# A change to a kernel

A Trainium2 kernel in raw Bass. Each change is traced through the code before it is run; then its result is given, and at the end why.

## The inputs

The reference program's inputs, by name, type and shape:

~~~text
L0_attn_x: float32 [16, 512, 256]
L0_attn_c_attn_w: float32 [768, 256]
L0_attn_c_attn_b: float32 [768]
L0_attn_q2l_w: float32 [32, 16]
L0_attn_q2l_b: float32 [32]
L0_attn_kv2l_w: float32 [32, 16]
L0_attn_kv2l_b: float32 [32]
L0_attn_l2o_w: float32 [16, 32]
L0_attn_l2o_b: float32 [16]
L0_attn_wqk_w: float32 [32, 32]
L0_attn_wqk_b: float32 [32]
L0_attn_cproj_w: float32 [256, 256]
L0_attn_cproj_b: float32 [256]
L0_ffn_wg: float32 [64, 256]
L0_ffn_shared_w1: float32 [1536, 256]
L0_ffn_shared_w2: float32 [256, 768]
L0_ffn_expert_w1: float32 [64, 1536, 256]
L0_ffn_expert_w2: float32 [64, 256, 768]
~~~

## The kernel

This version passes the check below. Parts that the changes do not touch are left out, as marked.

~~~python
from contextlib import ExitStack
import numpy as np
import concourse.bass as bass
from concourse import mybir
ALU = mybir.AluOpType
ACT = mybir.ActivationFunctionType
AX = mybir.AxisListType
F32 = mybir.dt.float32
BF16 = mybir.dt.bfloat16
I32 = mybir.dt.int32
P = 128
BATCH, SEQ, C = 16, 512, 256
TOK = BATCH * SEQ
CC = C // P
E, TOPK, CAP, F = 64, 8, 160, 768
FC = F // P
BLK = 512
TPB = BLK // P
NBLK = TOK // BLK
NT = TOK // P
ROW = C + E
GRP = 4
NG = E // GRP
TAIL = CAP - P
NH, HD, L = 16, 16, 32
EPS = 1e-5
FLT_EPS = float(np.finfo(np.float32).eps)
def need(eng, sem, value):
    if isinstance(value, int) and value <= 0:
        return
    eng.wait_ge(sem, value)
# ... lines 32 to 34 left out
    def step(self, instruction):
        instruction.then_inc(self.sem, 1)
        self.n += 1
# ... lines 38 to 49 left out
    for step in (lambda: dve.reciprocal(out[:], std[:]),
                 lambda: dve.tensor_tensor(tmp[:], out[:], out[:], ALU.mult),
                 lambda: dve.tensor_tensor(tmp[:], tmp[:], var[:], ALU.mult),
                 lambda: dve.tensor_scalar(tmp[:], tmp[:], -0.5, 1.5, ALU.mult, ALU.add),
                 lambda: dve.tensor_tensor(out[:], out[:], tmp[:], ALU.mult)):
        st.step(step())
        st.settle()
class Blk:
# ... lines 58 to 60 left out
    def plus(self, k):
        return Blk(self.pair, self.odd + k)
def pairs_loop(nc, eng, n_blocks, body, steps=None):
    body(Blk(0, 0), 2)
    start = steps.n if steps else 0
    body(Blk(0, 1), 2)
    per = 2 * (steps.n - start) if steps else 0
    turns = n_blocks // 2 - 2
    with eng.Fori(1, 1 + turns) as pair:
        if steps:
            steps.loop(pair - 1, per)
        body(Blk(pair, 0), 2)
        body(Blk(pair, 1), 2)
    if steps:
        steps.end_loop(turns)
    body(Blk(n_blocks // 2 - 1, 0), 1)
    body(Blk(n_blocks // 2 - 1, 1), 0)
def token_major(dram, i):
    return dram[bass.ds(i * BLK, BLK), :].rearrange("(t p) n -> p t n", p=P)
def ffn_dense(nc, tag, src, acc, xtab, cumtab, cend_dram, a):
    with ExitStack() as ctx:
        def sb(name, shape, dt=F32):
            return ctx.enter_context(nc.sbuf_tensor(f"{tag}_{name}", shape, dt))
        def sem(name):
            return nc.alloc_semaphore(f"{tag}_{name}")
        ident = sb("ident", [P, P])
        tri_f = sb("tri_f", [P, TPB, BLK])
        tri = sb("tri", [P, TPB, BLK], BF16)
# ... lines 89 to 94 left out
        xT = [sb(f"xT{b}", [P, CC, BLK]) for b in range(2)]
        hT = [sb(f"hT{b}", [P, FC, BLK]) for b in range(2)]
        silu = [sb(f"silu{b}", [P, BLK]) for b in range(2)]
        xout = [sb(f"xout{b}", [P, TPB, C]) for b in range(2)]
        gates_out = [sb(f"gates_out{b}", [P, TPB, E]) for b in range(2)]
        cum_sb = [sb(f"cum{b}", [E, BLK]) for b in range(2)]
# ... lines 101 to 125 left out
        def bank(name):
            return ctx.enter_context(nc.psum_tensor(f"{tag}_{name}", [P, 512], F32))
# ... lines 128 to 159 left out
        with nc.Block() as block:
            @block.sync
            def _(sp):
# ... lines 163 to 186 left out
                def turn(b, more):
                    need(sp, out_ready, 2 * (b.i - 1))
                    sp.dma_start(xres[b.odd][:], token_major(src, b.i)).then_inc(xres_in[b.odd], 16)
                    if more >= 2:
                        load_x(b.plus(2))
                        keep_xln(b.plus(2))
                    if more >= 1:
                        keep_route(b.plus(1))
# ... lines 195 to 202 left out
            def _(pool):
# ... lines 204 to 206 left out
            def _(pe):
# ... lines 208 to 216 left out
                def logits(b):
                    pe.wait_ge(xT_ready, b.i + 1)
                    for t in range(TPB):
                        for c in range(CC):
                            last = pe.matmul(side[0][:, t * E:(t + 1) * E], xT[b.odd][:, c, t * P:(t + 1) * P],
                                             wg_sb[:, c, :], start=(c == 0), stop=(c == CC - 1))
                    last.then_inc(logits_ready, 1)
                def ranks(b):
                    pe.wait_ge(route_ready, b.i + 1)
                    for t in range(TPB):
                        last = pe.matmul(side[1][0:E, t * P:BLK], mask[:, t, :], tri[:, t, t * P:BLK],
                                         start=(t == 0), stop=(t == TPB - 1), skip_group_check=True)
                    last.then_inc(cum_ready, 1)
                def up(b, f):
                    need(pe, h_ready, b.i * FC + f - 1)
                    for half, dst in ((0, up1[f % 2]), (1, up2[f % 2])):
                        for c in range(CC):
                            o = half * F + f * P
                            last = pe.matmul(dst[:], w1[:, c, o:o + P], xT[b.odd][:, c, :],
# ... lines 236 to 254 left out
                def turn(b, more):
                    if more:
                        turn_x(b.plus(1))
                    up(b, 0)
                    if more:
                        logits(b.plus(1))
                    for f in range(1, FC):
                        up(b, f)
                    if more:
                        ranks(b.plus(1))
# ... lines 265 to 267 left out
            def _(act):
# ... lines 269 to 271 left out
                def out_xT(b):
                    act.wait_ge(turned, b.i + 1)
                    act.activation(xT[b.odd][:, 0, :], side[0][:], ACT.Copy)
                    act.activation(xT[b.odd][:, 1, :], side[1][:], ACT.Copy).then_inc(xT_ready, 1)
# ... lines 276 to 286 left out
                def turn(b, more):
                    if more:
                        out_xT(b.plus(1))
                    silus(b, 0)
                    silus(b, 1)
                    if more:
                        exps(b.plus(1))
                    if more >= 2:
                        std_of(b.plus(2))
# ... lines 296 to 299 left out
            def _(dve):
# ... lines 301 to 361 left out
                def cum_out(b):
# ... lines 363 to 367 left out
                    st.step(dve.tensor_copy(carry[:], cum_sb[b.odd][:, BLK - 1:BLK]))
                    dve.tensor_copy(cend[:, bass.ds(b.i * TPB, TPB)],
                                    cum_sb[b.odd][:, P - 1:BLK:P]).then_inc(cum_read, 1)
# ... lines 371 to 392 left out
                def turn(b, more):
                    if more >= 2:
                        ln_stats(b.plus(2))
                    product(b, 0)
                    if more:
                        route_a(b.plus(1))
                    product(b, 1)
                    if more:
                        route_b(b.plus(1))
                    product(b, 2)
                    if more:
                        route_c(b.plus(1))
                    product(b, 3)
                    product(b, 4)
                    if more >= 2:
                        ln_apply(b.plus(2))
                    product(b, 5)
                    if more:
                        cum_out(b.plus(1))
                    out_sum(b)
                pairs_loop(nc, dve, NBLK, turn, st)
def ffn_routed(nc, tag, acc, xtab, cumtab, cend_dram, a):
# ... lines 415 to 417 left out
    with ExitStack() as ctx:
        def sb(name, shape, dt=F32):
            return ctx.enter_context(nc.sbuf_tensor(f"{tag}_{name}", shape, dt))
        def sem(name):
            return nc.alloc_semaphore(f"{tag}_{name}")
        def bank(name):
            return ctx.enter_context(nc.psum_tensor(f"{tag}_{name}", [P, 512], F32))
# ... lines 425 to 446 left out
        xT = sb("xT", [P, CC, GRP, CAP])
# ... lines 448 to 482 left out
        def groups_loop(eng, body, steps=None):
            start = steps.n if steps else 0
            body(0, 2)
            per = steps.n - start if steps else 0
            with eng.Fori(1, NG - 2) as g:
                if steps:
                    steps.loop(g - 1, per)
                body(g, 2)
            if steps:
                steps.end_loop(NG - 3)
            body(NG - 2, 1)
            body(NG - 1, 0)
        with nc.Block() as block:
            @block.sync
            def _(sp):
# ... lines 498 to 512 left out
            def _(pool):
# ... lines 514 to 558 left out
            def _(pe):
# ... lines 560 to 573 left out
                def up(g, k, s):
# ... lines 575 to 580 left out
                    for half, dst in ((0, up1[s]), (1, up2[s])):
                        for j in range(HF):
                            o = half * F + (s * HF + j) * P
                            for c in range(CC):
                                last = pe.matmul(dst[:, j * CAP:(j + 1) * CAP], w1[k][:, c, o:o + P],
                                                 xT[:, c, k, :], start=(c == 0), stop=(c == CC - 1))
# ... lines 587 to 623 left out
            def _(act):
                def out_xT(g):
                    act.wait_ge(turned, 2 * g + 1)
                    for c in range(CC):
                        last = act.activation(xT[:, c, :, 0:P], turn_x[c][:].rearrange("p (k n) -> p k n", k=GRP),
                                              ACT.Copy)
                    last.then_inc(xT_ready, 1)
                def out_xT_tail(g):
                    act.wait_ge(turned, 2 * g + 2)
                    for c in range(CC):
                        last = act.activation(xT[:, c, :, P:CAP],
# ... lines 635 to 664 left out
            def _(dve):
# ... lines 666 to 717 left out
                    x = g * GRP + k
                    dve.wait_ge(silu_ready, 2 * x + s + 1)
                    need(dve, down_ready, x - 1)
                    dve.tensor_tensor(hT[k % 2][:, s * HF:(s + 1) * HF, :],
                                      up1[s][:, 0:HF * CAP].rearrange("p (f n) -> p f n", f=HF),
                                      silu[s][:].rearrange("p (f n) -> p f n", f=HF), ALU.mult).then_inc(h_ready, 1)
                def weigh(g, k):
                    x = g * GRP + k
                    dve.wait_ge(back_ready, x + 1)
                    if k == 0:
                        dve.wait_ge(wy_ready, g + 1)
                    need(dve, y_added, 32 * (x - GRP + 1))
                    st.step(dve.tensor_scalar(y[:, k, :], back[:, 0:C], wy[:, k:k + 1], None, ALU.mult))
                    dve.tensor_scalar(yt[:, k, :], back[0:TAIL, C:2 * C], wyt[:, k:k + 1], None, ALU.mult)\
                       .then_inc(y_ready, 1)
                dve.wait_ge(const_in, 16 * N_CONST)
                tiles_of(0)
                tokens_of(0)
                x_indices(0)
                y_indices(0)
                tiles_of(1)
                tokens_of(1)
                gate_weights(0)
                def turn(g, more):
                    if more >= 1:
                        x_indices(g + 1)
                    product(g, 0, 0)
                    if more >= 2:
                        tiles_of(g + 2)
                    product(g, 0, 1)
                    for k in range(1, GRP):
                        product(g, k, 0)
                        product(g, k, 1)
                        weigh(g, k - 1)
                        if k == 2 and more >= 2:
                            tokens_of(g + 2)
                    weigh(g, GRP - 1)
                    if more >= 1:
                        y_indices(g + 1)
                        gate_weights(g + 1)
                groups_loop(dve, turn, st)
HC = NH // 4
STACK = 3 * L
SHIFT = STACK + 2
# ... lines 762 to 769 stand in the diff
         [("latq", 0), ("latq_s", 0), ("latk", 0), ("latk_s", 0)],
         [("qk", 0), ("latq", 1), ("latq_s", 1), ("max", 12)],
         [("latk", 1), ("latk_s", 1), ("max", 13)],
         [("qk", 1), ("latq", 2), ("latq_s", 2), ("max", 14)],
         [("latk", 2), ("latk_s", 2), ("max", 15)],
         [("qk", 2), ("max", 0), ("max", 1)],
         [("max", 2), ("max", 3)],
         [("max", 4)],
         [("max", 5)],
         [("max", 6), ("max", 7)],
# ... lines 780 to 785 stand in the diff
    scale = float(np.float32(L ** -0.5))
    FR = mybir.dt.float32r
    with ExitStack() as ctx:
        def sb(name, shape, dt=F32):
            return ctx.enter_context(nc.sbuf_tensor(f"{tag}_{name}", shape, dt))
        def sem(name):
            return nc.alloc_semaphore(f"{tag}_{name}")
        def bank(name):
            return ctx.enter_context(nc.psum_tensor(f"{tag}_{name}", [P, 512], F32))
        ident = sb("ident", [P, P])
        ident_b = sb("ident_b", [P, P], BF16)
        masks_f = sb("masks_f", [P, 2, P])
        masks = sb("masks", [P, 2, P], BF16)
        wqk_in = sb("wqk_in", [P, CC, 2 * C])
        latq_w = sb("latq_w", [P, 2, 2, P])
        latk_w = sb("latk_w", [P, 2, 2, P])
        qk_w = sb("qk_w", [P, P])
        cols = sb("cols", [P, 9])
        cos = sb("cos", [P, BLK])
        sin = sb("sin", [P, BLK])
        kv8 = sb("kv8", [L, P])
        l2o8 = sb("l2o8", [L, P])
        bmask = sb("bmask", [P, P])
        wv = sb("wv", [P, 2, C])
        bv = sb("bv", [P, 2])
        kvb = sb("kvb", [L, 1])
        l2ob = sb("l2ob", [P, C])
        at8 = sb("at8", [P, P])
        wvp = sb("wvp", [P, CC, C])
        bvb = sb("bvb", [P, 2, P])
        kvbb = sb("kvbb", [L, P])
        vbias = sb("vbias", [P, C])
        wp = sb("wp", [P, CC, C])
        pbias = sb("pbias", [P, C])
        xin = sb("xin", [P, TPB, C])
        xres = sb("xres", [P, TPB, C])
        xln = sb("xln", [P, TPB, C])
        xT = sb("xT", [P, CC, BLK])
        qT = sb("qT", [P, CC, BLK])
        kT = sb("kT", [P, CC, BLK])
        rot1 = sb("rot1", [P, BLK])
        rot2 = sb("rot2", [P, BLK])
        rotq = sb("rotq", [P, BLK])
        rotk = sb("rotk", [P, BLK])
        K_HI, K_LO, Q_HI, Q_LO = range(4)
        parts = [sb(f"parts{b}", [P, 4, BLK], FR) for b in range(2)]
        stacks = sb("stacks", [SHIFT, NH - 4, 2, BLK], FR)
        stacks3 = [sb(f"stacks3_{b}", [SHIFT, 4, 2, BLK], FR) for b in range(2)]
        v = sb("v", [P, TPB, NH, L])
        negmax = sb("negmax", [P, TPB, NH])
        m_hi = sb("m_hi", [NH, BLK], FR)
        m_lo = sb("m_lo", [NH, BLK], FR)
        PW = BLK + (BLK - P) + (BLK - 2 * P) + P
        PO = [0, BLK, BLK + BLK - P, PW - P]
        prob = [sb(f"prob{b}", [P, PW]) for b in range(2)]
        o_sb = sb("o", [P, HC, BLK])
        orec = sb("orec", [P, TPB, 4])
        ytok = sb("ytok", [P, TPB, C])
        yT = sb("yT", [P, CC, BLK])
# ... lines 845 to 851 left out
        unused = sb("unused", [P, 1])
        work = [bank(f"work{b}") for b in range(2)]
        smax = [bank(f"smax{b}") for b in range(2)]
        score = [bank(f"score{b}") for b in range(3)]
        obank = bank("obank")
        const_in = sem("const_in")
        set_up = sem("set_up")
        set_mm = sem("set_mm")
        x_in = sem("x_in")
        xres_in = sem("xres_in")
        stack_in = [sem(f"stack_in{c}") for c in range(HC)]
        shift_in = sem("shift_in")
        out_kept = sem("out_kept")
        vec = sem("vec")
        var_ready = sem("var_ready")
        std_ready = sem("std_ready")
        ln_ready = sem("ln_ready")
        front_ready = sem("front_ready")
        front_act = sem("front_act")
        front_dve = sem("front_dve")
        back_ready = sem("back_ready")
        back_act = sem("back_act")
        back_dve = sem("back_dve")
        split_ready = sem("split_ready")
        rotq_ready = sem("rotq_ready")
        smax_ready = sem("smax_ready")
        smax_read = sem("smax_read")
        neg_ready = sem("neg_ready")
        m_ready = sem("m_ready")
        score_ready = sem("score_ready")
        exp_ready = sem("exp_ready")
        pv_ready = sem("pv_ready")
        o_out = sem("o_out")
        xres_ready = sem("xres_ready")
        N_CONST = 17
        items = [x for slot in SLOTS for x in slot if x[0] != "max"]
        front = [x for x in items if x not in BACK]
        assert len(items) % 2 == 0 and [x for x in items if x in BACK] == BACK
        assert items[-2:] == front[-2:] and not any(name in BY_SCALAR for name, _ in items[-2:])
        NFA, NFD = read_before(front, len(front), True), read_before(front, len(front), False)
        NBA, NBD = read_before(BACK, len(BACK), True), read_before(BACK, len(BACK), False)
        def slot_items(k, with_front, with_back):
            return [x for x in SLOTS[k] if x[0] != "max" and (with_back if x in BACK else with_front)]
        def slot_heads(k):
# ... lines 896 to 901 stand in the diff
            else:
                eng.wait_ge(front_ready, len(front) * i + front.index(item) + 1)
        def taken_by(item):
            scalar = item[0] in BY_SCALAR
            if item in BACK:
                return (back_act, NBA, read_before(BACK, BACK.index(item) + 1, True)) if scalar else \
                       (back_dve, NBD, read_before(BACK, BACK.index(item) + 1, False))
            return (front_act, NFA, read_before(front, front.index(item) + 1, True)) if scalar else \
                   (front_dve, NFD, read_before(front, front.index(item) + 1, False))
        def wait_taken(eng, i, item):
            s, per, place = taken_by(item)
            eng.wait_ge(s, per * i + place)
        max_order = [h for slot in SLOTS for name, h in slot if name == "max"]
        MAX_AT = {h: n for n, h in enumerate(max_order)}
        def stacked(b, h):
            return stacks[:, h, :, :] if h < NH - 4 else stacks3[b.odd][:, h - (NH - 4), :, :]
        def turns_of(c):
            at = CHUNKS.index(c)
            return at % 2, CHUNKS[at - 2]
        with nc.Block() as block:
            @block.sync
            def _(sp):
                n = 0
                for dst_, s in ((ident, a["ident"]), (masks_f, a["masks"]), (wqk_in, a["wqkin"]),
                                (latq_w, a["latq"]), (latk_w, a["latk"]), (qk_w, a["qkw"]), (cols, a["cols"]),
                                (cos, a["cos"]), (sin, a["sin"]), (kv8, a["kv8"]), (l2o8, a["l2o8"]),
                                (bmask, a["bmask"]), (wv, a["wv"]), (bv, a["bv"]), (kvb, a["kvb"]),
                                (wp, a["wp"])):
                    sp.dma_start(dst_[:], s).then_inc(const_in, 16)
                    n += 1
                sp.dma_start(l2ob[:], a["l2ob"].unsqueeze(0).to_broadcast([P, C])).then_inc(const_in, 16)
                sp.dma_start(pbias[:], a["pbias"].unsqueeze(0).to_broadcast([P, C])).then_inc(const_in, 16)
                assert n + 2 == N_CONST + 1
                def load_x(i):
                    need(sp, ln_ready, i)
                    sp.dma_start(xin[:], token_major(src, i)).then_inc(x_in, 16)
                def stack(b, c):
                    own, _ = turns_of(c)
                    sp.wait_ge(split_ready, HC * b.i + CHUNKS.index(c) + 1)
                    need(sp, score_ready, 3 * (NH * (b.i - (2 if c == 3 else 1)) + 4 * c + 4))
                    for h in range(4):
                        rows = slice(L * h, L * (h + 1))
                        for r, (k_part, q_part) in enumerate(((K_HI, Q_HI), (K_LO, Q_HI), (K_HI, Q_LO))):
                            sp.dma_start(stacked(b, 4 * c + h)[L * r:L * (r + 1), :, :].bitcast(F32),
                                         parts[own][rows, k_part:q_part + 1:q_part - k_part, :].bitcast(F32))\
                                .then_inc(stack_in[c], 16)
                def shift(b):
                    sp.wait_ge(m_ready, b.i + 1)
                    for r, part in ((STACK, m_hi), (STACK + 1, m_lo)):
                        sp.dma_start(stacks[r:r + 1, :, 1, :].bitcast(F32), part[0:NH - 4, :].bitcast(F32))\
                            .then_inc(shift_in, 16)
                        sp.dma_start(stacks3[b.odd][r:r + 1, :, 1, :].bitcast(F32), part[NH - 4:NH, :].bitcast(F32))\
                            .then_inc(shift_in, 16)
                def keep_out(i):
                    sp.wait_ge(back_dve, NBD * (i + 1))
                    sp.dma_start(token_major(dst, i), xout[:]).then_inc(out_kept, 16)
                load_x(0)
                load_x(1)
                for c in CHUNKS:
                    stack(Blk(0, 0), c)
                shift(Blk(0, 0))
                def turn(b, more):
                    i = b.i
                    if more >= 2:
                        load_x(i + 2)
                    if more:
                        stack(b.plus(1), CHUNKS[0])
                    if not isinstance(i, int) or i > 0:
                        keep_out(i - 1)
                    sp.dma_start(xres[:], token_major(src, i)).then_inc(xres_in, 16)
                    if more:
                        for c in CHUNKS[1:]:
                            stack(b.plus(1), c)
                        shift(b.plus(1))
                pairs_loop(nc, sp, BATCH, turn)
                keep_out(BATCH - 1)
                sp.wait_ge(out_kept, 16 * BATCH)
            @block.tensor
# ... lines 980 to 989 stand in the diff
                    return bank_of(item)
                def front_item(i, item, with_back):
                    name, c = item
                    if name == "xT" and c == 0:
                        pe.wait_ge(ln_ready, i + 1)
                    if (name, c) == ("q", 0):
                        wait_taken(pe, i, ("xT", CC - 1))
                    if (name, c) == ("latq", CHUNKS[0]):
                        wait_taken(pe, i, ("q", CC - 1))
                    if (name, c) == ("latk", CHUNKS[0]):
                        wait_taken(pe, i, ("k", CC - 1))
                    if name == "qk":
                        pe.wait_ge(rotq_ready, HC * i + CHUNKS.index(c) + 1)
                    w = to_bank(i, item, True, with_back)
                    if name == "xT":
                        for t in range(TPB):
                            last = pe.transpose(w[:, t * P:(t + 1) * P], xln[:, t, c * P:(c + 1) * P], ident[:])
                    elif name in ("q", "k"):
                        o = (C if name == "k" else 0) + c * P
                        for h in range(CC):
                            last = pe.matmul(w[:], wqk_in[:, h, o:o + P], xT[:, h, :],
                                             start=(h == 0), stop=(h == CC - 1))
                    elif name == "v":
                        for t in range(2):
                            tok = (2 * c + t) * P
                            for h in range(CC):
                                last = pe.matmul(w[:, t * C:(t + 1) * C], xT[:, h, tok:tok + P], wvp[:, h, :],
                                                 start=(h == 0), stop=(h == CC - 1))
                    elif name == "qk":
                        last = pe.matmul(w[:], qk_w[:], rotq[:], start=True, stop=True)
                    else:
                        lw, x = (latq_w, qT) if "q" in name[3:4] else (latk_w, kT)
                        last = pe.matmul(w[:], lw[:, c % 2, int(name.endswith("_s")), :], x[:, c // 2, :],
                                         start=True, stop=True)
                    last.then_inc(front_ready, 1)
                def max_tile(b, h, t):
                    if h % 4 == 0 and t == 0:
                        pe.wait_ge(stack_in[h // 4], 16 * 12 * (b.i + 1))
                    if h == 4 * CHUNKS[0] and t == 0:
                        need(pe, m_ready, b.i)
                    n = TPB * (NH * b.i + MAX_AT[h]) + t
                    need(pe, smax_read, n - 1)
                    s, st_ = smax[t % 2], stacked(b, h)
                    pe.matmul(s[:, 0:(t + 1) * P], st_[0:STACK, 1, t * P:(t + 1) * P],
                              st_[0:STACK, 0, 0:(t + 1) * P], start=True, stop=False)
                    pe.matmul(s[:, t * P:(t + 1) * P], ident_b[:], masks[:, 0, :], start=False, stop=True)\
                      .then_inc(smax_ready, 1)
                def turn_maxima(i):
                    pe.wait_ge(smax_read, TPB * NH * (i + 1))
# ... lines 1039 to 1058 stand in the diff
                        pe.wait_ge(exp_ready, 3 * x + kt + 1)
                    if kt == 0:
                        if h == 0:
                            wait_taken(pe, i, ("v", 1))
                            need(pe, o_out, HC * i)
                        elif h % 4 == 0:
                            pe.wait_ge(o_out, HC * i + h // 4)
                    q = L * (h % 4)
                    last = pe.matmul(obank[q:q + L, kt * P:BLK], v[:, kt, h, :],
                                     prob[h % 2][:, PO[kt]:PO[kt] + BLK - kt * P],
                                     start=(kt == 0), stop=(kt == TPB - 1))
                    if kt == TPB - 1:
                        last.then_inc(pv_ready, 1)
                def back_item(i, item, w):
                    name, c = item
                    if name == "o":
                        pe.wait_ge(o_out, HC * i + c + 1)
                        for t in range(TPB):
                            last = pe.transpose(w[:, t * P:(t + 1) * P], o_sb[:, c, t * P:(t + 1) * P], ident[:])
                    elif name == "yT":
                        if c == 0:
                            wait_taken(pe, i, ("o", HC - 1))
                        for t in range(TPB):
                            last = pe.transpose(w[:, t * P:(t + 1) * P], ytok[:, t, c * P:(c + 1) * P], ident[:])
                    else:
                        if c == 0:
                            wait_taken(pe, i, ("yT", CC - 1))
                        for t in range(2):
                            tok = (2 * c + t) * P
                            for h in range(CC):
                                last = pe.matmul(w[:, t * C:(t + 1) * C], yT[:, h, tok:tok + P], wp[:, h, :],
                                                 start=(h == 0), stop=(h == CC - 1))
                    last.then_inc(back_ready, 1)
                pe.wait_ge(const_in, 16 * (N_CONST + 1))
                pe.matmul(work[0][:, 0:P], kv8[:], l2o8[:], start=True, stop=True).then_inc(set_mm, 1)
                pe.wait_ge(set_up, 1)
                for h in range(CC):
                    for g in range(2):
                        pe.matmul(work[1][:, h * C + g * P:h * C + (g + 1) * P], wv[:, g, h * P:(h + 1) * P],
                                  at8[:], start=True, stop=True)
                for g in range(2):
                    pe.matmul(score[0][:, g * P:(g + 1) * P], bvb[:, g, :], at8[:], start=True, stop=False)
                    last = pe.matmul(score[0][:, g * P:(g + 1) * P], kvbb[:], l2o8[:], start=False, stop=True)
                last.then_inc(set_mm, 1)
                pe.wait_ge(set_up, 2)
                for k in range(len(SLOTS)):
                    for item in slot_items(k, True, False):
                        front_item(0, item, False)
                    for h in slot_heads(k):
                        for t in range(TPB):
                            max_tile(Blk(0, 0), h, t)
                turn_maxima(0)
# ... lines 1111 to 1143 stand in the diff
                def std_of(i):
                    act.wait_ge(var_ready, i + 1)
                    act.activation(std[:], varp[:], ACT.Sqrt).then_inc(std_ready, 1)
                def take(i, item):
                    name, c = item
                    if name not in BY_SCALAR:
                        return
                    wait_ready(act, i, item)
                    w = bank_of(item)
                    if name == "xT":
                        act.activation(xT[:, c, :], w[:], ACT.Copy).then_inc(front_act, 1)
                    elif name == "q":
                        act.activation(qT[:, c, :], w[:], ACT.Identity, bias=cols[:, c:c + 1]).then_inc(front_act, 1)
                    elif name == "k":
                        act.activation(kT[:, c, :], w[:], ACT.Identity, bias=cols[:, 2 + c:3 + c])\
                           .then_inc(front_act, 1)
                    else:
                        act.activation(yT[:, c, :], w[:], ACT.Copy).then_inc(back_act, 1)
                def exps(i, h):
                    x = NH * i + h
                    need(act, pv_ready, x - 1)
                    for j, width in ((0, BLK), (1, BLK - P), (2, BLK - P)):
                        act.wait_ge(score_ready, 3 * x + j + 1)
                        act.activation(prob[h % 2][:, PO[j]:PO[j] + width], score[j][:, 0:width], ACT.Exp,
                                       scale=scale).then_inc(exp_ready, 1)
                def o_take(i, c):
                    act.wait_ge(pv_ready, NH * i + 4 * c + 4)
                    if c == 0:
                        need(act, back_ready, len(BACK) * (i - 1) + HC)
                    act.activation(o_sb[:, c, :], obank[:], ACT.Copy).then_inc(o_out, 1)
                act.wait_ge(const_in, 16 * (N_CONST + 1))
                std_of(0)
                std_of(1)
                for item in front:
                    take(0, item)
                def turn(b, more):
                    i = b.i
                    def banked(k):
                        for item in slot_items(k, more > 0, not isinstance(i, int) or i > 0):
                            take(i - 1 if item in BACK else i + 1, item)
                    banked(0)
                    for h in range(NH):
                        exps(i, h)
                        banked(h + 1)
# ... lines 1188 to 1192 left out
                    banked(NH + 1)
                pairs_loop(nc, act, BATCH, turn)
                for item in BACK:
                    take(BATCH - 1, item)
            @block.gpsimd
            def _(pool):
# ... lines 1199 to 1203 left out
                pairs_loop(nc, pool, BATCH, turn)
            @block.vector
            def _(dve):
# ... lines 1207 to 1227 left out
                def take(i, item):
# ... lines 1229 to 1233 left out
                    if name == "v":
                        if c == 0:
                            need(dve, pv_ready, NH * i)
                        for t in range(2):
                            last = dve.tensor_tensor(v[:, 2 * c + t, :, 0:HD],
                                                     w[:, t * C:(t + 1) * C].rearrange("p (h d) -> p h d", h=NH),
                                                     vbias[:].rearrange("p (h d) -> p h d", h=NH), ALU.add)
# ... lines 1241 to 1243 left out
                    elif name == "o":
# ... lines 1245 to 1251 left out
                    elif name == "proj":
# ... lines 1253 to 1257 left out
                    elif name == "qk":
                        bias = cols[:, 8:9]
                        own, before = turns_of(c)
                        p_ = parts[own]
                        need(dve, stack_in[before], 16 * 12 * (i + (CHUNKS.index(c) >= 2)))
# ... lines 1263 to 1269 left out
                    else:
# ... lines 1271 to 1275 left out
                        else:
# ... lines 1277 to 1279 left out
                            if is_q:
                                dve.tensor_tensor(rotq[:], rot1[:], rot2[:], ALU.add).then_inc(rotq_ready, 1)
                                dve.wait_ge(rotq_ready, HC * i + CHUNKS.index(c) + 1)
                            else:
                                need(dve, split_ready, HC * i + CHUNKS.index(c))
                                st.step(dve.tensor_tensor(rotk[:], rot1[:], rot2[:], ALU.add))
                            st.settle()
                def maxima(i, h):
                    for t in range(TPB):
                        n = TPB * (NH * i + MAX_AT[h]) + t
# ... lines 1290 to 1294 left out
                def split_maxima(i):
                    dve.wait_ge(neg_ready, i + 1)
                    need(dve, shift_in, 64 * i)
                    st.step(dve.tensor_copy(m_hi[:], smax[0][0:NH, :]))
                    st.settle()
                    dve.tensor_tensor(m_lo[:], smax[0][0:NH, :], m_hi[:].bitcast(F32), ALU.subtract)\
                       .then_inc(m_ready, 1)
                dve.wait_ge(const_in, 16 * (N_CONST + 1))
                st.step(dve.tensor_copy(ident_b[:], ident[:]))
                st.step(dve.tensor_copy(masks[:], masks_f[:]))
# ... lines 1305 to 1320 left out
                dve.tensor_tensor(vbias[:], score[0][:, 0:C], l2ob[:], ALU.add).then_inc(set_up, 1)
# ... lines 1322 to 1325 left out
                for k in range(len(SLOTS)):
                    for item in slot_items(k, True, False):
                        take(0, item)
                    for h in slot_heads(k):
# ... lines 1330 to 1332 left out
                def turn(b, more):
                    i = b.i
                    for k in range(len(SLOTS)):
                        if k == len(SLOTS) - 1 and more:
                            split_maxima(i + 1)
                        for item in slot_items(k, more > 0, not isinstance(i, int) or i > 0):
                            take(i - 1 if item in BACK else i + 1, item)
                        if more:
                            for h in slot_heads(k):
# ... lines 1342 to 1346 left out
                pairs_loop(nc, dve, BATCH, turn, st)
                for item in BACK:
                    take(BATCH - 1, item)
def program(nc, a):
    def scratch(name, shape):
        return nc.dram_tensor(name, shape, F32, kind="Internal").ap()
# ... lines 1353 to 1359 left out
    attention(nc, "at", x1, x2, a)
    ffn_dense(nc, "d2", x2, a["out"], xtab, cumtab, cend, a)
    ffn_routed(nc, "r2", a["out"], xtab, cumtab, cend, a)
def laid_out(v):
    f = {k: np.asarray(x) for k, x in v.items()}
# ... lines 1365 to 1375 left out
    tri = np.zeros((P, TPB, BLK), np.float32)
    for t in range(TPB):
        tri[:, t, :] = np.arange(BLK)[None, :] >= t * P + part[:, None]
    m["tri"] = tri
    m["slot"] = np.stack([part] * GRP + [P + part % TAIL, part], 1).astype(np.float32)
    first = GRP * np.arange(NG)
    m["erow"] = np.stack([np.broadcast_to(first + k, (P, NG)) for k in range(GRP)]
                         + [first[None] + part[:, None] // TAIL], 2).astype(np.float32)
# ... lines 1384 to 1411 left out
    m["l2ob"] = np.tile(f["L0_attn_l2o_b"], NH)
# ... lines 1413 to 1415 left out
    m["masks"] = np.stack([hidden, hidden.T], 1).astype(np.float32)
    return {k: np.ascontiguousarray(x) for k, x in m.items()}
def kernel(**inputs):
# ... lines 1419 to 1422 left out
    args = {k: nc.dram_tensor(f"in_{k}", x.shape, F32, kind="ExternalInput").ap() for k, x in arrays.items()}
    args["out"] = nc.dram_tensor("out_0", (TOK + P, C), F32, kind="ExternalOutput").ap()
    program(nc, args)
    r = run_bass_kernel_spmd(nc, [{f"in_{k}": x for k, x in arrays.items()}], core_ids=[0])
    return r.results[0]["out_0"][0:TOK].reshape(BATCH, SEQ, C)
~~~

## The check

Each version is built for the chip and then run in the instruction-level simulator with its race detector on. The run must end, and the outputs must be finite and agree with the reference within bounds. A version can fail by a data race, a semaphore race, a deadlock, NaN or inf, wrong values, a read of memory that it has not written, or a refusal by the build. The simulator fills memory that was never written with NaN and refuses most reads of bytes that still belong to an earlier tile.

## Change 1, to the kernel above

~~~diff
--- before.py
+++ after.py
@@ -762,8 +762,8 @@
 CHUNKS = (3, 0, 1, 2)
 BACK = [("o", c) for c in range(HC)] + [("yT", c) for c in range(CC)] + [("proj", u) for u in range(2)]
 BY_SCALAR = ("xT", "q", "k", "yT")
-SLOTS = [[("o", 0), ("o", 1), ("xT", 0), ("xT", 1)],
-         [("q", 0), ("q", 1), ("o", 2), ("o", 3)],
+SLOTS = [[("o", 0), ("xT", 0), ("o", 1), ("xT", 1)],
+         [("o", 2), ("q", 0), ("o", 3), ("q", 1)],
          [("k", 0), ("k", 1), ("latq", 3), ("latq_s", 3)],
          [("latk", 3), ("latk_s", 3), ("yT", 0), ("yT", 1)],
          [("qk", 3), ("proj", 0), ("proj", 1)],
@@ -780,6 +780,10 @@
          [("max", 8), ("max", 9)],
          [("max", 10), ("max", 11)],
          [("v", 0), ("v", 1)]]
+def mixed(n_own, n_taken):
+    steps = [((n + 1.0) / n_own, True, n) for n in range(n_own)]
+    steps += [((n + 0.9) / n_taken, False, n) for n in range(n_taken)]
+    return [(own, n) for _, own, n in sorted(steps)]
 def read_before(items, n, scalar):
     return sum((name in BY_SCALAR) == scalar for name, _ in items[:n])
 def attention(nc, tag, src, dst, a):
@@ -896,6 +900,10 @@
             return [h for name, h in SLOTS[k] if name == "max"]
         def bank_of(item):
             return work[items.index(item) % 2]
+        def before(item, with_front, with_back):
+            at = items.index(item)
+            earlier = [x for x in items[at % 2:at:2] if (with_back if x in BACK else with_front)]
+            return earlier[-1] if earlier else None
         def wait_ready(eng, i, item):
             if item in BACK:
                 eng.wait_ge(back_ready, len(BACK) * i + BACK.index(item) + 1)
@@ -980,10 +988,8 @@
             def _(pe):
                 def to_bank(i, item, with_front, with_back):
                     turn_i = i + 1 if item in BACK else i - 1
-                    at = items.index(item)
-                    before = [x for x in items[at % 2:at:2] if (with_back if x in BACK else with_front)]
-                    if before:
-                        x = before[-1]
+                    x = before(item, with_front, with_back)
+                    if x:
                         wait_taken(pe, turn_i + (-1 if x in BACK else 1), x)
                     else:
                         need(pe, front_dve, NFD * (turn_i + 1))
@@ -1039,20 +1045,19 @@
                     for t in range(TPB):
                         last = pe.transpose(smax[0][0:NH, t * P:(t + 1) * P], negmax[:, t, :], ident[:])
                     last.then_inc(neg_ready, 1)
-                def scores(b, h):
+                def scores(b, h, kt):
                     x = NH * b.i + h
-                    if h == 0:
+                    if h == 0 and kt == 0:
                         pe.wait_ge(shift_in, 64 * (b.i + 1))
                     st_ = stacked(b, h)
-                    for kt in range(TPB):
-                        s, o = (score[kt], 0) if kt < 3 else (score[2], BLK - 2 * P)
-                        if kt < 3:
-                            need(pe, exp_ready, 3 * (x - 1) + kt + 1)
-                        pe.matmul(s[:, o:o + BLK - kt * P], st_[:, 0, kt * P:(kt + 1) * P], st_[:, 1, kt * P:BLK],
-                                  start=True, stop=False)
-                        last = pe.matmul(s[:, o:o + P], ident_b[:], masks[:, 1, :], start=False, stop=True)
-                        if kt != 2:
-                            last.then_inc(score_ready, 1)
+                    s, o = (score[kt], 0) if kt < 3 else (score[2], BLK - 2 * P)
+                    if kt < 3:
+                        need(pe, exp_ready, 3 * (x - 1) + kt + 1)
+                    pe.matmul(s[:, o:o + BLK - kt * P], st_[:, 0, kt * P:(kt + 1) * P], st_[:, 1, kt * P:BLK],
+                              start=True, stop=False)
+                    last = pe.matmul(s[:, o:o + P], ident_b[:], masks[:, 1, :], start=False, stop=True)
+                    if kt != 2:
+                        last.then_inc(score_ready, 1)
                 def weighted(i, h, kt):
                     x = NH * i + h
                     if kt < 3:
@@ -1111,33 +1116,40 @@
                 def turn(b, more):
                     i = b.i
                     with_front, with_back = more > 0, not isinstance(i, int) or i > 0
-                    def banked(k):
-                        for item in slot_items(k, with_front, with_back):
-                            if item in BACK:
-                                back_item(i - 1, item, to_bank(i - 1, item, with_front, with_back))
+                    def banked(item):
+                        if item in BACK:
+                            back_item(i - 1, item, to_bank(i - 1, item, with_front, with_back))
+                        else:
+                            front_item(i + 1, item, with_back)
+                    for item in slot_items(0, with_front, with_back):
+                        banked(item)
+                    for h in range(NH):
+                        here = slot_items(h + 1, with_front, with_back)
+                        tiles = [(m, t) for m in slot_heads(h + 1) if more for t in range(TPB)]
+                        early = TPB if not here and len(tiles) == 2 * TPB else 0
+                        for own, n in mixed(TPB, early):
+                            if own:
+                                scores(b, h, n)
                             else:
-                                front_item(i + 1, item, with_back)
-                    banked(0)
-                    for h in range(NH):
-                        scores(b, h)
-                        banked(h + 1)
-                        tiles = [(m, t) for m in slot_heads(h + 1) for t in range(TPB)] if more else []
-                        per = len(tiles) // TPB
-                        for kt in range(TPB):
-                            for m, t in tiles[kt * per:(kt + 1) * per]:
-                                max_tile(b.plus(1), m, t)
-                            if h:
-                                weighted(i, h - 1, kt)
+                                max_tile(b.plus(1), *tiles[n])
+                        for own, n in mixed(TPB if h else 0, len(here) + len(tiles) - early):
+                            if own:
+                                weighted(i, h - 1, n)
+                            elif n < len(here):
+                                banked(here[n])
+                            else:
+                                max_tile(b.plus(1), *tiles[n - len(here) + early])
                     if more:
                         turn_maxima(i + 1)
                     for kt in range(TPB):
                         weighted(i, NH - 1, kt)
-                    banked(NH + 1)
+                    for item in slot_items(NH + 1, with_front, with_back):
+                        banked(item)
                 pairs_loop(nc, pe, BATCH, turn)
                 wait_taken(pe, BATCH - 2, BACK[-1])
-                for n, item in enumerate(BACK):
-                    if n >= 2:
-                        wait_taken(pe, BATCH - 1, BACK[n - 2])
+                for item in BACK:
+                    if before(item, False, True):
+                        wait_taken(pe, BATCH - 1, before(item, False, True))
                     back_item(BATCH - 1, item, bank_of(item))
             @block.scalar
             def _(act):
~~~

### Trace

1. Hunks in order.
 - `SLOTS[0]` and `SLOTS[1]`: reordered, so `items.index`, and with it `bank_of`, changes for `o`, `xT` and `q`.
 - `mixed`: new build-time helper.
 - `before(item, with_front, with_back)`: new helper, the old `to_bank` search moved out.
 - `to_bank`: calls it.
 - `scores`: now takes one `kt`; touches `score[0..2]`, `exp_ready`, `score_ready`, `shift_in`.
 - PE `turn`: four score tiles mixed with up to four max tiles, then `weighted` mixed with banked items and the remaining max tiles; touches `smax`, `work`, `obank`.
 - PE tail: the waits come from `before` instead of `BACK[n - 2]`.

2. Numbering. New indices: o0=0, xT0=1, o1=2, xT1=3, o2=4, q0=5, o3=6, q1=7, k0=8, k1=9, latq3=10, latq_s3=11, latk3=12, latk_s3=13, yT0=14, yT1=15, qk3=16, proj0=17, proj1=18, latq0=19, and on to v0=34, v1=35. That is 36 items, even, ending in v0 and v1. The order within `BACK` and within `front` is unchanged, so the asserts hold and every `read_before` place keeps its value. All `o` items now use `work[0]`; all `xT` and `q` items use `work[1]`.

3. Is every bank reuse still waited for in the middle turns? At turn b, o0 has no earlier item and waits `front_dve >= NFD * (b + 1)`. That covers v0 and v1 of batch b, both taken by DVE. xT0 has turn_i = b as well, and the same wait frees `work[1]`. Then o1 waits for o0 of batch b-1, xT1 for xT0 of b+1, o2 for o1, q0 for xT1, o3 for o2, q1 for q0, k0 for o3, k1 for q1. Batch arithmetic for k0: turn_i = (b+1)-1 = b, minus 1 for a BACK item gives b-1. That is right.

4. First turns. In the prologue the back items are absent: k0 finds no even predecessor, and `need(front_dve, 0)` emits nothing. The set-up use of `work[0]` precedes `pe.wait_ge(set_up, 2)`, after which the first front items start. In turn 0, k0 waits `front_dve >= NFD`, which covers v0 of batch 0, the last user of `work[0]`. latq_s0 (20) then skips proj1 and waits for qk3 (16), its true predecessor there.

5. Last turn and tail. With front absent and i=15, yT1 (15) has no odd BACK predecessor and waits `front_dve >= 16*NFD`. v1 of batch 15 was the last user, so this suffices. In the tail yT1 gets no wait of its own: is `work[1]` free? Its last user was proj0 of batch 14. `wait_taken(pe, BATCH - 2, BACK[-1])` waits for proj1, which DVE counts after proj0 on the same `back_dve`. The bank is free. o0 in `work[0]` follows proj1 under the same wait; o1, o2 and o3 each wait for the previous one; yT0 waits for o3, proj0 for yT1, proj1 for yT0. The old `BACK[n - 2]` rule would no longer match the banks, and it is gone.

6. Can the tighter alternation deadlock? ScalarE takes xT0 and xT1 in `banked(0)` before `exps(0)`, so q0's wait is met. q1 waits for ScalarE to take q0, in `banked(1)` after `exps(0)`; PE has issued all four score tiles of head 0 by then. `exps(0)` also needs `pv_ready >= 16i - 1`, an earlier turn. o1 waits for DVE to take o0, and DVE takes o0 without needing xT0.

7. A sharper question: o3 now precedes q1, and o3 waits `o_out >= HC * i + 4`. If `o_take(i, 3)` were issued in the next turn after `banked(1)`, ScalarE would wait for q1 while PE waited at o3. The calls of `o_take` are in lines 1188 to 1192, left out. But after `pairs_loop(nc, act, BATCH, turn)` only `take` follows, and the tail's o3 still needs the last `o_out`. So the fourth take falls inside its own turn, before the next turn's `banked(0)`. No cycle arises.

8. Slot 2 at h=1: `mixed(4, 4)` gives k0, w0, k1, w1, latq3, w2, latq_s3, w3. latq3 waits for k0, taken after `exps(1)`. That needs `scores(1)`, issued already, and `pv_ready >= 16i`, the previous batch. In general a banked item of slot h+1 needs at most `exps(h)`, whose inputs are scores(h) and head h-2's products, both earlier on PE. `weighted` at h%4==0 needs `o_out`. It runs in PE iteration h+1, after scores(h+1), and ScalarE has no banked work in slots 4 to 17 that could block that take.

9. The helper's edges: `mixed(0, m)` and `mixed(m, 0)` iterate an empty range, so nothing divides by zero. Keys grow with n, so each kind keeps its order. With early=4 the second phase indexes `tiles[n - len(here) + early]`: with no `here` it runs over 4..7. For slot 10, `here` is qk2 and early=0; n=0 is qk2, n=1..8 index tiles 0..7. When `more` is 0 the tile list is empty and early=0.

10. Early max tiles occur at h=10, 13, 14, 15 (slots 11, 14, 15, 16), before some score tiles. They need `stack_in[c]`. SP's `stack` for chunk 2 needs scores through head 11; head 8 comes at h=14, so these are done. Chunks 0 and 1 were first waited for at h=9 and h=11, after heads 3 and 7 were scored. Tile numbers stay consecutive, so `need(pe, smax_read, n - 1)` still protects `smax[t % 2]`. DVE's `maxima` follows the same slot order and needs no scores of head h.

11. PSUM groups. Each score tile opens and closes its own group before a max tile enters, and max tiles write `smax` only. kt=3 opens a group in `score[2]` after kt=2's closed. Its `first_mm` clears bits, not data, as the Trainium skill's PSUM page states, so columns 0:256 stay. ScalarE reads `score[2]` only after the third increment, put on kt=3; PE matmuls complete in order. The `obank` group is now interrupted by transposes and matmuls in `work`, another bank, so its bits stay untouched.

12. SBUF order. Alternating xT and q with the o items changes no count: ScalarE overwrites `xT` only after `front_ready` for the new transpose, which PE completes after the previous v matmuls. `o_sb` is guarded by `back_ready` up to the fourth o, and `ytok` is written after a newer o transpose that follows the old yT ones. SP's `stack` waits on `score_ready`, still three per head. DVE's local `before` in `take` shadows the helper only there, where it is not called.

13. Weighing: no fault follows from the printed lines. The riskiest new access is the tail's unguarded write of yT1 to `work[1]`, closed by `wait_taken(pe, BATCH - 2, BACK[-1])`. Next is o3 ahead of q1, resting on where the left-out `o_take` call stands; the ScalarE tail closes that. The forecast is a pass.

Verdict before the run: it passes the check (chance of passing: 90 in 100).

### Result

The version passed the check.

## Why change 1 passed

A near version failed with a data race:

~~~text
PsumBankConflict: PSUM bank conflict (core 0): DVE READ(at_work0) and the earlier PE WRITE(at_work0) both use PSUM bank 0, partitions 0-31, and nothing orders them: the earlier instruction is PE instruction #10193 and engine DVE is only synchronized with PE instructions through #10189.
Prior Instruction I-8868 :  PE Matmult out=[dt.float32@at_work0_set+384:[[512, 128], [1, 128]]] in=[dt.float32@at_ident_set:[[128, 128], [1, 128]], dt.float32@at_o_set+896:[[2048, 128], [1, 128]]] start_tensor_calc=True stop_tensor_calc=True is_transpose=True tile_size=(128, 128) tile_position=(0, 0)  update:S[at_back_ready]++1
[cut]
~~~

From that version to this one (the hunks that bear on the fault; 4 others are left out):

~~~diff
--- before.py
+++ after.py
@@ -897,4 +901,8 @@
         def bank_of(item):
             return work[items.index(item) % 2]
+        def before(item, with_front, with_back):
+            at = items.index(item)
+            earlier = [x for x in items[at % 2:at:2] if (with_back if x in BACK else with_front)]
+            return earlier[-1] if earlier else None
         def wait_ready(eng, i, item):
             if item in BACK:
@@ -1138,7 +1148,7 @@
                 pairs_loop(nc, pe, BATCH, turn)
                 wait_taken(pe, BATCH - 2, BACK[-1])
-                for n, item in enumerate(BACK):
-                    if n >= 2:
-                        wait_taken(pe, BATCH - 1, BACK[n - 2])
+                for item in BACK:
+                    if before(item, False, True):
+                        wait_taken(pe, BATCH - 1, before(item, False, True))
                     back_item(BATCH - 1, item, bank_of(item))
             @block.scalar
~~~

The place most easily broken was the PE tail after `pairs_loop`. The new `SLOTS` order puts `("o", 0)` and `("o", 1)` at indices 0 and 2, so `bank_of` gives both `work[0]`. The near version already has that order, but its tail still waited for `BACK[n - 2]`, and only from n = 2. So o1 was transposed into `work[0]` with no wait for DVE's take of o0.

The message fits. The earlier PE write goes to `at_work0_set+384` from `at_o_set+896`; 896 = 512 + 3·128, which is c = 1, t = 3, the last transpose of o1. It carries the `at_back_ready` increment. DVE is synchronized with PE only through #10189, four instructions before #10193, so the DVE read is very likely the take of o0. The message does not name the item read or the batch.

Here `before(item, False, True)` returns o0 for o1, and `wait_taken(pe, BATCH - 1, ...)` orders the two. In the turns, `to_bank` already searched by bank. In the starting kernel the banks alternate along `BACK` up to yT1, which made n - 2 right there; proj0 and proj1 break the alternation but were covered by the waits for yT1 and by DVE and ScalarE counting their takes in order.

The deciding rule is in the message, and in the PSUM page: two engines may not use one bank and quadrant unordered.

On a chip. No chip run of this version is shown, and a pass in the simulator leaves that open.

The trace in hindsight. The forecast was right. Step 5 decided it: it recomputes the tail's predecessors by bank, has o1 wait for o0, and notes that the `BACK[n - 2]` rule "would no longer match the banks", which is the near version's fault. Step 13 ranks yT1 as the riskiest access; the near run broke at o1, which step 5 had closed. Step 7 rested on the left-out `o_take` call, inferred from the ScalarE tail; the pass settles that doubt about a deadlock. Step 12 leaned on left-out DVE lines for `ytok`; the simulator reported nothing there. The pass also leaves no reported conflict at yT1 or in the early max tiles.

To carry over. When a change reorders a list whose index parity selects a PSUM bank, recompute the previous user of the bank at every wait, the tail after the loop included, where a fixed distance such as `BACK[n - 2]` can name an item in another bank and leave the first reuse without a wait.
